# A change to a kernel

A Trainium2 kernel in raw Bass. Each change is traced through the code before it is run; then its result is given, and at the end why.

## The inputs

From the reference program:

~~~python
kernel_name = 'mk_xattn_ffn_d4_seqx_r8_74d624'
~~~

The reference program's inputs, by name, type and shape:

~~~text
x: float32 [64, 128, 128]
ctx_1024: float32 [64, 120, 128]
mask_BxS2_bf0: bool [64, 120]
mask_1x1xSxS2_ik0: int32 [1, 1, 128, 120]
L0_xattn_Wq: float32 [128, 128]
L0_xattn_bq: float32 [128]
L0_xattn_Wk: float32 [128, 128]
L0_xattn_bk: float32 [128]
L0_xattn_Wv: float32 [128, 128]
L0_xattn_bv: float32 [128]
L0_xattn_Wo: float32 [128, 128]
L0_xattn_bo: float32 [128]
L0_ffn_prototypes: float32 [32, 128]
L0_ffn_B: float32 [32, 16, 128]
L0_ffn_A: float32 [32, 128, 16]
L0_ffn_bias: float32 [32, 128]
L0_ffn_temp: float32 []
L1_xattn_wq: float32 [128, 128]
L1_xattn_bq: float32 [128]
L1_xattn_wk: float32 [128, 128]
L1_xattn_bk: float32 [128]
L1_xattn_wv: float32 [128, 128]
L1_xattn_bv: float32 [128]
L1_xattn_wo: float32 [128, 128]
L1_xattn_bo: float32 [128]
L1_ffn_shared_up: float32 [2, 64, 128]
L1_ffn_shared_down: float32 [2, 128, 64]
L1_ffn_routed_up: float32 [16, 64, 128]
L1_ffn_routed_down: float32 [16, 128, 64]
L1_ffn_router_w: float32 [16, 128]
L2_xattn_W_q: float32 [128, 128]
L2_xattn_b_q: float32 [128]
L2_xattn_W_k: float32 [128, 128]
L2_xattn_b_k: float32 [128]
L2_xattn_W_v: float32 [128, 128]
L2_xattn_b_v: float32 [128]
L2_xattn_W_o: float32 [128, 128]
L2_xattn_b_o: float32 [128]
L2_ffn_wg: float32 [128, 8]
L2_ffn_w1: float32 [8, 128, 512]
L2_ffn_b1: float32 [8, 512]
L2_ffn_w2: float32 [8, 512, 128]
L2_ffn_b2: float32 [8, 128]
L3_xattn_Wq: float32 [128, 128]
L3_xattn_Wk: float32 [128, 128]
L3_xattn_Wv: float32 [128, 128]
L3_xattn_Wo: float32 [128, 128]
L3_ffn_ln1_scale: float32 [128]
L3_ffn_ln1_shift: float32 [128]
L3_ffn_wq: float32 [128, 128]
L3_ffn_wk: float32 [128, 128]
L3_ffn_wv: float32 [128, 128]
L3_ffn_wo: float32 [128, 128]
L3_ffn_bo: float32 [128]
L3_ffn_ln2_scale: float32 [128]
L3_ffn_ln2_shift: float32 [128]
L3_ffn_gate_w: float32 [128, 8]
L3_ffn_w1: float32 [8, 128, 256]
L3_ffn_w2: float32 [8, 128, 256]
L3_ffn_w3: float32 [8, 256, 128]
~~~

## The kernel

This version passes the check below. Parts that the changes do not touch are left out, as marked.

~~~python
from contextlib import ExitStack
import concourse.bass as bass
import numpy as np
from concourse import mybir
F32 = mybir.dt.float32
BF16 = mybir.dt.bfloat16
F32R = mybir.dt.float32r
U8 = mybir.dt.uint8
I32 = mybir.dt.int32
ALU = mybir.AluOpType
ACT = mybir.ActivationFunctionType
AX = mybir.AxisListType
P = 128
D = 128
NB = 64
GB = 4
NG = NB // GB
GT = GB * P
NH = 16
HD = D // NH
KC = 120
STRIDE = 4
KCLS = KC // STRIDE
PARTS = 8
# ... lines 25 to 30 stand in the diff
    eng.wait_ge(sem, value)
class Namespace:
    pass
def allocator(nc, stack):
    numbers = []
    def zero_semaphores():
        numbers.sort()
        runs = []
        for n in numbers:
            if runs and runs[-1].stop == n:
                runs[-1] = range(runs[-1].start, n + 1)
            else:
                runs.append(range(n, n + 1))
        for run in runs:
            nc.gpsimd.sem_clear(run)
        nc.all_engine_barrier()
    stack.callback(zero_semaphores)
    def sb(name, shape, dt=F32):
        return stack.enter_context(nc.sbuf_tensor(name, shape, dt))
    def ps(name, shape, dt=F32):
        return stack.enter_context(nc.psum_tensor(name, shape, dt))
    def sem(name):
        handle = stack.enter_context(nc.semaphore(name))
        numbers.append(handle.num)
        return handle
    return sb, ps, sem
# ... lines 57 to 63 left out
def pairs_loop(eng, end, body):
    body(0)
    with eng.Fori(2, end - 1, 2) as g:
        body(g)
class Norm:
    def __init__(self, nc, R, sb, sem, name):
        self.nc, self.R = nc, R
        self.mean = sb(name + "_mean", [P, NB])
        self.rstd = sb(name + "_rstd", [P, NB])
        self.work = sb(name + "_work", [P, 4, NB])
        self.steps = sem(name + "_norm_steps")
        self.var_ready = sem(name + "_var_ready")
        self.std_ready = sem(name + "_std_ready")
    def vector(self, dve):
# ... lines 78 to 81 left out
        v.tensor_tensor(w[:, 1, :], s[:, :, 1], s[:, :, 4], ALU.subtract).then_inc(self.steps, 1)
        v.tensor_tensor(w[:, 2, :], s[:, :, 2], s[:, :, 5], ALU.add).then_inc(self.steps, 1)
        dve.wait_ge(self.steps, 3)
        v.tensor_scalar(self.mean[:], w[:, 0, :], 0.5, None, ALU.mult).then_inc(self.steps, 1)
        v.tensor_tensor(w[:, 3, :], w[:, 1, :], w[:, 1, :], ALU.mult).then_inc(self.steps, 1)
        dve.wait_ge(self.steps, 5)
        v.scalar_tensor_tensor(w[:, 0, :], w[:, 3, :], D / 4.0, w[:, 2, :], ALU.mult, ALU.add).then_inc(self.steps, 1)
        dve.wait_ge(self.steps, 6)
        v.tensor_scalar(w[:, 1, :], w[:, 0, :], 1.0 / D, EPS, ALU.mult, ALU.add).then_inc(self.var_ready, 1)
# ... lines 91 to 96 left out
    def apply(self, dve, g, h):
        for j in range(GB):
            b = g * GB + j
            last = self.nc.vector.tensor_scalar(h[:, j, :], self.R.x[:, b, :],
                                                self.mean[:, bass.ds(b, 1)], self.rstd[:, bass.ds(b, 1)],
                                                ALU.subtract, ALU.mult)
        return last
# ... lines 104 to 107 left out
def residual(nc, R, dve, sem, g, out, done):
    xg = R.x[:, bass.ds(g * GB, GB), :]
    nc.vector.tensor_tensor(xg, xg, out, ALU.add).then_inc(sem, 1)
    dve.wait_ge(sem, done)
    for j in range(GB):
        b = g * GB + j
        nc.vector.bn_stats(R.stats[:, b, :], R.x[:, b, :]).then_inc(R.stats_done, 1)
def load_phase(nc, R, I):
    with ExitStack() as stack:
# ... lines 117 to 122 stand in the diff
                for i in range(4):
                    q = slice(i * NB // 4, (i + 1) * NB // 4)
                    sp.dma_start(R.x[:, q, :], I["x"][:, q, :]).then_inc(x_in[i], 16)
# ... lines 126 to 133 stand in the diff
                    if b % (NB // 4) == 0:
                        dve.wait_ge(x_in[b // (NB // 4)], 16)
                    nc.vector.bn_stats(R.stats[:, b, :], R.x[:, b, :]).then_inc(R.stats_done, 1)
def renorm_phase(nc, R, out):
    view = out.rearrange("b t d -> t b d")
    with ExitStack() as stack:
        sb, ps, sem = allocator(nc, stack)
        norm = Norm(nc, R, sb, sem, "renorm")
        shift = sb("renorm_shift", [P, NB])
        y_ready, shift_ready = sem("y_ready"), sem("shift_ready")
        kept = [sem(f"kept{i}") for i in range(PARTS)]
        with nc.Block() as block:
            @block.sync
            def _(sp):
                for i in range(PARTS):
                    q = slice(i * NB // PARTS, (i + 1) * NB // PARTS)
                    sp.dma_start(view[:, q, :], R.x[:, q, :]).then_inc(kept[i], 16)
                for i in range(PARTS):
                    sp.wait_ge(kept[i], 16)
            @block.scalar
            def _(act):
                norm.scalar(act)
                act.wait_ge(shift_ready, 1)
                for i in range(PARTS):
                    act.wait_ge(kept[i], 16)
                    for b in range(i * NB // PARTS, (i + 1) * NB // PARTS):
                        nc.scalar.activation(R.x[:, b, :], R.x[:, b, :], ACT.Identity, scale=norm.rstd[:, b:b + 1],
                                             bias=shift[:, b:b + 1]).then_inc(y_ready, 1)
            @block.vector
            def _(dve):
                norm.vector(dve)
                nc.vector.scalar_tensor_tensor(shift[:], norm.mean[:], -1.0, norm.rstd[:], ALU.mult,
                                               ALU.mult).then_inc(shift_ready, 1)
                for b in range(NB):
                    dve.wait_ge(y_ready, b + 1)
                    nc.vector.bn_stats(R.stats[:, b, :], R.x[:, b, :]).then_inc(R.stats_done, 1)
def attention_phase(nc, R, I, name, wq, wk, wv, wo, bq=None, bk=None, bv=None, bo=None, hepos=False,
                    own_keys=False, mask=None, causal=None, pad=None, ln=None):
    packed = not hepos
    TR = 3 * 32
# ... lines 174 to 179 left out
    W = 4 * KN
    steps_of = ["ht", "k", "q", "v"] if own_keys else ["k", "ht", "q", "v"]
    slot_of = dict(zip(steps_of, (0, 1, 2, 3) if U == 1 else (0, 4, 8 if mask is not None else 7, 13) if not own_keys else (1, 4, 8, 13)))
    with ExitStack() as stack:
        sb, ps, sem = allocator(nc, stack)
        n_ = lambda s: f"{name}_{s}"
        norm = Norm(nc, R, sb, sem, name)
# ... lines 187 to 193 left out
        H = sb(n_("h"), [P, GB, D])
# ... lines 195 to 203 left out
        slots = sb(n_("slots"), [TR, 4] if packed else [P, 4, STRIDE])
# ... lines 205 to 237 left out
        h_ready, h_used = sem(n_("h_ready")), sem(n_("h_used"))
# ... lines 239 to 248 left out
        rd_ready, ct_ready, o_done, x_added = (sem(n_(s)) for s in ("rd_ready", "ct_ready", "o_done", "x_added"))
# ... lines 250 to 273 left out
        with nc.Block() as block:
# ... lines 275 to 327 left out
                    def pair(g):
                        ctx_load(g + 2, 0)
                        ctx_load(g + 3, 1)
# ... lines 331 to 333 left out
                def pair(g):
                    ctx_load(g + 2, 0)
                    stack_terms(g + 1, 1)
                    ctx_load(g + 3, 1)
                    stack_terms(g + 2, 0)
# ... lines 339 to 604 left out
            def _(pe):
# ... lines 606 to 633 left out
                def scores(g, s, par):
# ... lines 635 to 648 left out
                    if pad is not None:
                        b = g * GB + j
                        rows = padb[0:1, b, :].unsqueeze(1).to_broadcast([1, 4, KC])
# ... lines 652 to 726 left out
def ctx_count(g, par):
    return (g + 2 - par) * 8
# ... lines 729 to 737 stand in the diff
    m, eq, r = scratch
    bc = lambda a: a.unsqueeze(2).to_broadcast([P, NB, E])
    for it in range(k):
        link(v.tensor_reduce(m[:], cur, AX.X, ALU.max))
        link(v.tensor_tensor(eq[:], cur, bc(m[:]), ALU.is_equal))
        link(v.tensor_tensor(eq[:], eq[:], rank[:].unsqueeze(1).to_broadcast([P, NB, E]), ALU.mult))
        link(v.tensor_reduce(r[:], eq[:], AX.X, ALU.max))
        one = each[it] if each is not None else eq[:]
# ... lines 746 to 752 left out
def routing_part(nc, R, I, name, X, kind, wr, loads, extra, splits=()):
    E = X.E
    TOP = {"proto": 2, "shared": 4, "capacity": 2, "swiglu": 2}[kind]
    with ExitStack() as stack:
        sb, ps, sem = allocator(nc, stack)
        n_ = lambda s: f"{name}r_{s}"
# ... lines 759 to 765 stand in the diff
        ex = sb(n_("ex"), [P, NB, E])
        dist = sb(n_("dist"), [P, NB, E])
        TR = [ps(n_(f"tr{i}"), [P, 512]) for i in range(2)]
        LG = [ps(n_(f"lg{i}"), [P, GB, E]) for i in range(2)]
        small_in, big_in = sem(n_("small_in")), sem(n_("big_in"))
        raw = [sb(n_(f"raw{i}"), hi.shape) for i, (_, hi, _) in enumerate(splits)]
        raw_in = [sem(n_(f"raw_in{i}")) for i in range(len(splits))]
        high_ready, low_ready = sem(n_("high_ready")), sem(n_("low_ready"))
        h_ready, tr_ready, hs_ready, lg_ready, l_ready = (sem(n_(s)) for s in
                                                         ("h_ready", "tr_ready", "hs_ready", "lg_ready", "l_ready"))
        ht_in, chain, act_step, pe_step = [sem(n_(f"ht_in{i}")) for i in range(2)], sem(n_("chain")), sem(n_("act_step")), sem(n_("pe_step"))
        act_go, pe_go, scans, x2_ready = (sem(n_(s)) for s in ("act_go", "pe_go", "scans", "x2_ready"))
        if kind == "proto":
# ... lines 779 to 783 left out
            PQ = ps(n_("pq"), [P, E])
        if kind == "swiglu":
            lnc = sb(n_("lnc"), [P, 2])
        if kind == "capacity":
# ... lines 788 to 793 stand in the diff
            CUM = [ps(n_(f"cum{i}"), [P, NB * E]) for i in range(2)]
            TOT = [ps(n_("tot0"), [P, NB * E]), ps(n_("tot1"), [P, NB * E])]
        n_small = 2 + {"proto": 1, "shared": 0, "capacity": 1, "swiglu": 2}[kind]
        with nc.Block() as block:
            @block.sync
            def _(sp):
                sp.dma_start(WR[:], wr).then_inc(small_in, 16)
                sp.dma_start(rank[:], extra["rank"].to_broadcast([P, E])).then_inc(small_in, 16)
                if kind == "proto":
                    sp.dma_start(temp[:, 0:1], extra["temp"].to_broadcast([P, 1])).then_inc(small_in, 16)
                if kind == "swiglu":
                    for c in range(2):
                        sp.dma_start(lnc[:, c:c + 1], extra["ln"][c].rearrange("(p a) -> p a", a=1)).then_inc(small_in, 16)
                if kind == "capacity":
                    sp.dma_start(tri[:], I["tri"]).then_inc(small_in, 16)
                for i, (w, hi, lo) in enumerate(splits):
# ... lines 810 to 815 stand in the diff
                def pair(g):
                    keep(g, 0)
                    keep(g + 1, 1)
                pairs_loop(sp, NG, pair)
                for i in range(2):
                    sp.wait_ge(ht_in[i], 8 * NG)
                sp.wait_ge(big_in, 16 * len(loads))
            @block.gpsimd
            def _(pool):
                for i, (w, hi, lo) in enumerate(splits):
                    pool.wait_ge(high_ready, i + 1)
                    nc.gpsimd.tensor_tensor(lo[:], raw[i][:], hi[:].bitcast(F32), ALU.subtract).then_inc(low_ready, 1)
            @block.tensor
            def _(pe):
# ... lines 830 to 833 left out
                    t.matmul(PQ[:], R.ones[:], protoT2[:], start=True, stop=True).then_inc(pe_step, 1)
                def turn(g, par):
# ... lines 836 to 842 stand in the diff
                    at_least(pe, l_ready, g - 1)
                    for j in range(GB):
# ... lines 845 to 847 left out
                def pair(g):
                    turn(g + 1, 1)
# ... lines 850 to 856 stand in the diff
                if kind == "capacity":
                    for i in range(2):
# ... lines 859 to 862 left out
            @block.scalar
            def _(act):
                a = nc.scalar
                norm.scalar(act)
# ... lines 867 to 873 stand in the diff
                    else:
                        ins = a.activation(HS[par][:], TR[par][:], ACT.Copy)
                    ins.then_inc(hs_ready, 1)
                def lg(g, par):
                    act.wait_ge(lg_ready, g + 1)
                    a.activation(X.logits[:, bass.ds(g * GB, GB), :], LG[par][:], ACT.Copy).then_inc(l_ready, 1)
                hs(0, 0)
                def pair(g):
                    hs(g + 1, 1)
                    lg(g, 0)
                    hs(g + 2, 0)
                    lg(g + 1, 1)
# ... lines 886 to 898 left out
            def _(dve):
                v = nc.vector
                count = [0]
                def link(ins):
                    count[0] += 1
                    ins.then_inc(chain, 1)
                    dve.wait_ge(chain, count[0])
                norm.vector(dve)
                dve.wait_ge(small_in, 16 * n_small)
                if kind == "proto":
                    link(v.tensor_tensor(protoT2[:], WR[:], WR[:], ALU.mult))
                    dve.wait_ge(pe_step, 1)
                    link(v.tensor_copy(psq[:], PQ[:]))
                    link(v.tensor_scalar(temp[:, 1:2], temp[:, 0:1], -1.0, None, ALU.mult))
                    link(v.tensor_tensor(temp[:, 0:1], temp[:, 0:1], temp[:, 1:2], ALU.max))
                    link(v.tensor_scalar(temp[:, 0:1], temp[:, 0:1], 0.1, None, ALU.max))
# ... lines 915 to 920 stand in the diff
                        dve.wait_ge(h_ready, g + 1)
                        at_least(dve, x2_ready, (g - 1) * GB)
                        for j in range(GB):
                            b = g * GB + j
                            v.scalar_tensor_tensor(junk[:, par, j, :], H[par][:, j, :], 1.0, H[par][:, j, :], ALU.mult, ALU.mult,
                                                   accum_out=x2[:, bass.ds(b, 1)]).then_inc(x2_ready, 1)
                def pair(g):
                    ln_group(g, 0)
                    ln_group(g + 1, 1)
# ... lines 930 to 933 left out
                for i, (w, hi, lo) in enumerate(splits):
                    dve.wait_ge(raw_in[i], 16)
                    v.tensor_copy(hi[:], raw[i][:]).then_inc(high_ready, 1)
# ... lines 937 to 940 left out
                dve.wait_ge(l_ready, NG)
# ... lines 942 to 944 left out
                if kind == "proto":
# ... lines 946 to 957 left out
                    v.tensor_tensor(ex[:], dist[:], bc(m[:]), ALU.subtract).then_inc(act_go, 1)
                    dve.wait_ge(act_step, 2)
                else:
                    link(v.tensor_reduce(m[:], L[:], AX.X, ALU.max))
                    v.tensor_tensor(ex[:], L[:], bc(m[:]), ALU.subtract).then_inc(act_go, 1)
# ... lines 963 to 966 left out
                G = X.gates[:]
                if kind == "shared":
                    link(v.tensor_reduce(m[:], ex[:], AX.X, ALU.add))
                    link(v.tensor_tensor(G, G, ex[:], ALU.mult))
                else:
                    link(v.tensor_tensor(G, G, ex[:], ALU.mult))
                    link(v.tensor_reduce(m[:], G, AX.X, ALU.add))
                link(v.reciprocal(r[:], m[:]))
# ... lines 975 to 980 stand in the diff
                        dve.wait_ge(pe_step, i + 1)
                        link(v.tensor_copy(total[i][:], TOT[i][:].rearrange("p (b e) -> p b e", e=E)))
                        for e in range(E):
                            ins = v.tensor_tensor_scan(run[i][:, :, e], ones64[:], total[i][:, :, e], 0.0, ALU.mult,
# ... lines 985 to 991 left out
                        link(v.tensor_tensor(total[i][:], CUM[i][:].rearrange("p (b e) -> p b e", e=E), total[i][:],
                                             ALU.add))
                        if i == 1:
                            link(v.tensor_tensor(total[1][:], total[1][:],
# ... lines 996 to 1003 stand in the diff
    if before_lo is not None:
        before_lo()
    return t.matmul(out, w_hi, a_lo, start=False, stop=stop)
def gated_rows_phase(nc, R, I, name, kind):
    E = 32 if kind == "proto" else 16
    BL = 4 if kind == "proto" else 9
    UNG = 0 if kind == "proto" else 1
    AR = 4 if kind == "proto" else 6
    TERMS = 96 // E
    K3 = TERMS * E
    LAG = 2 if kind == "proto" else 3
    COPY_UNIT, SUM_UNIT, ADD_UNIT = (2, 3, 3) if kind == "proto" else (3, 4, 5)
    with ExitStack() as stack:
        sb, ps, sem = allocator(nc, stack)
        n_ = lambda s: f"{name}_{s}"
        X = Experts(nc, R, sb, sem, name, E)
        HI = {w: sb(n_(w + "hi"), [P, BL * P], F32R) for w in ("up", "down")}
        LO = {w: sb(n_(w + "lo"), [P, BL * P], F32R) for w in ("up", "down")}
        SEL = sb(n_("sel"), [K3, BL - UNG, P], BF16)
        loads = [(SEL[:], I[n_("sel")])]
        if kind == "proto":
            BI = sb(n_("bias"), [K3, D])
            BI3 = [sb(n_(f"bias{i}"), [K3, D], BF16) for i in range(3)]
            loads += [(BI[E * i:E * (i + 1), :], I[n_("bias")]) for i in range(TERMS)]
        extra = {"rank": I[f"rank{E}"], "temp": I["temp"] if kind == "proto" else None}
        splits = [(I[n_(w)], HI[w], LO[w]) for w in ("up", "down")]
# ... lines 1030 to 1034 left out
        XH = [sb(n_(f"xh{i}"), [P, GT], F32R) for i in range(2)]
        XL = [sb(n_(f"xl{i}"), [P, GT], F32R) for i in range(2)]
        A = [sb(n_(f"a{i}"), [P, GT]) for i in range(2)]
        AG = [sb(n_(f"ag{i}"), [P, GT]) for i in range(2)]
        AH = [sb(n_(f"ah{i}"), [P, GT], F32R) for i in range(AR)]
        AL = [sb(n_(f"al{i}"), [P, GT], F32R) for i in range(AR)]
        YS = [sb(n_(f"ys{i}"), [P, GT]) for i in range(2)]
        PU = [ps(n_(f"pu{i}"), [P, 512]) for i in range(2)]
        PG = [ps(n_(f"pg{i}"), [P, 512]) for i in range(2)]
        PO = [ps(n_(f"po{i}"), [P, GT]) for i in range(2)]
        PT3 = ps(n_("pt3"), [K3, GT], BF16)
        PX = ps(n_("px"), [P, GB, D])
        names = ("split", "gs_ready", "gt_psum", "gt_ready", "xh_ready", "xl_ready", "up_ready", "ge_ready", "a_ready",
                 "ag_ready", "hi_ready", "lo_ready", "dn_ready", "ys_ready", "px_ready", "x_added", "zeroed", "bias_split")
        Z = {s: sem(n_(s)) for s in names}
# ... lines 1050 to 1056 left out
        with nc.Block() as block:
            @block.gpsimd
            def _(pool):
                pool.wait_ge(Z["split"], 5)
                if TERMS > 3:
                    pool.wait_ge(Z["zeroed"], 1)
                def stage(g, par):
                    at_least(pool, Z["gt_psum"], g - 1)
                    src = g3[:, bass.ds(g * GB, GB), :, :].rearrange("p b t e -> p b (t e)")
                    nc.gpsimd.tensor_copy(GS[par][:], src).then_inc(Z["gs_ready"], 1)
                def pair(g):
                    stage(g, 0)
                    stage(g + 1, 1)
                pairs_loop(pool, NG, pair)
            @block.vector
            def _(dve):
# ... lines 1073 to 1076 left out
                    v.tensor_copy(XH[par][:], src).then_inc(Z["xh_ready"], 1)
                    dve.wait_ge(Z["xh_ready"], g + 1)
                    v.tensor_tensor(XL[par][:], src, XH[par][:].bitcast(F32), ALU.subtract).then_inc(Z["xl_ready"], 1)
# ... lines 1080 to 1108 left out
                def low(g, c, par):
                    n = g * BL + c
                    q = par * BL + c
                    dve.wait_ge(Z["hi_ready"], n + 1)
                    at_least(dve, Z["dn_ready"], n - AR + 1)
                    v.tensor_tensor(AL[q % AR][:], AG[q % 2][:], AH[q % AR][:].bitcast(F32),
                                    ALU.subtract).then_inc(Z["lo_ready"], 1)
# ... lines 1116 to 1137 left out
                def rows(g, c, par):
                    n = g * BL + c
                    q = par * BL + c
                    act.wait_ge(Z["up_ready"], n + 1)
                    at_least(act, Z["ag_ready"], n - 1)
                    a.activation(A[q % 2][:], PU[q % 2][:], func).then_inc(Z["a_ready"], 1)
                def high(g, c, par):
                    n = g * BL + c
                    q = par * BL + c
                    act.wait_ge(Z["ag_ready"], n + 1)
                    at_least(act, Z["dn_ready"], n - AR + 1)
                    a.activation(AH[q % AR][:], AG[q % 2][:], ACT.Copy).then_inc(Z["hi_ready"], 1)
                def sums(g, par):
                    act.wait_ge(Z["dn_ready"], (g + 1) * BL)
                    at_least(act, Z["px_ready"], g - 1)
                    a.activation(YS[par][:], PO[par][:], ACT.Copy).then_inc(Z["ys_ready"], 1)
# ... lines 1154 to 1204 left out
                def sums_turn(g, par):
                    pe.wait_ge(Z["ys_ready"], g + 1)
                    at_least(pe, Z["x_added"], g)
                    for j in range(GB):
                        last = t.transpose(PX[:, j, :], YS[par][:, j * P:(j + 1) * P], R.ident[:])
                    last.then_inc(Z["px_ready"], 1)
# ... lines 1211 to 1226 left out
def gated_outputs_phase(nc, R, I, name, kind, out=None):
    E = 8
    HB = 4 if kind == "capacity" else 2
    N = E * HB
    two = kind == "swiglu"
    LAG = 3 if two else 2
# ... lines 1233 to 1235 left out
    with ExitStack() as stack:
        sb, ps, sem = allocator(nc, stack)
        n_ = lambda s: f"{name}_{s}"
        X = Experts(nc, R, sb, sem, name, E)
        pieces = [("w1", N * P), ("wd", N * D)] + ([("w2", N * P)] if two else [])
        HI = {w: sb(n_(w + "hi"), [P, cols], F32R) for w, cols in pieces}
        LO = {w: sb(n_(w + "lo"), [P, cols], F32R) for w, cols in pieces}
        SEL = sb(n_("sel"), [K3, E, P], BF16)
        loads = [(SEL[:], I[n_("sel")])]
        if not two:
            B1, B2 = sb(n_("b1"), [P, N]), sb(n_("b2"), [P, E])
            loads += [(B1[:], I[n_("b1")]), (B2[:], I[n_("b2")])]
        extra = {"rank": I["rank8"], "cap": 2 * NB * P // E, "ln": (I["ln2_scale"], I["ln2_shift"]) if two else None}
        splits = [(I[n_(w)], HI[w], LO[w]) for w, _ in pieces]
# ... lines 1250 to 1254 left out
        XH = [sb(n_(f"xh{i}"), [P, GT], F32R) for i in range(2)]
        XL = [sb(n_(f"xl{i}"), [P, GT], F32R) for i in range(2)]
        A = [sb(n_(f"a{i}"), [P, GT]) for i in range(2)]
        AH = [sb(n_(f"ah{i}"), [P, GT], F32R) for i in range(4)]
        AL = [sb(n_(f"al{i}"), [P, GT], F32R) for i in range(4)]
        S = [sb(n_(f"s{i}"), [P, GT]) for i in range(2)] if two else None
        YG = [sb(n_(f"yg{i}"), [P, GT]) for i in range(2)]
        YA = [sb(n_(f"ya{i}"), [P, GT]) for i in range(2)]
        GX = [sb(n_(f"gx{i}"), [P, GT]) for i in range(2)]
        PU = [ps(n_(f"pu{i}"), [P, 512]) for i in range(2)]
        PV = [ps(n_(f"pv{i}"), [P, 512]) for i in range(2)] if two else None
        PY = [ps(n_(f"py{i}"), [P, GT]) for i in range(2)]
        PG = ps(n_("pg"), [P, GT])
        PT = ps(n_("pt"), [P, GB, D])
        Z = {s: sem(n_(s)) for s in ("split", "zeroed", "gs_ready", "gt_psum", "gt_ready", "xh_ready", "xl_ready",
                                     "up_ready", "s_ready", "a_ready", "hi_ready", "lo_ready", "dn_ready", "ge_ready",
                                     "gx_ready", "yg_ready", "ya_ready", "px_ready", "x_added", "presummed")}
# ... lines 1272 to 1280 left out
        with nc.Block() as block:
# ... lines 1282 to 1284 left out
                    def load(g, par):
                        sp.dma_start(KEPT[par][:], view[:, bass.ds(g * GB, GB), :]).then_inc(kept_in[par], 16)
# ... lines 1287 to 1293 left out
                    def pair(g):
                        turn_over(g, 0)
                        turn_over(g + 1, 1)
# ... lines 1297 to 1304 left out
            def _(pool):
# ... lines 1306 to 1310 left out
                def group(g, par, first, last):
                    if not last:
                        stage(g + 1, 1 - par)
                    for e in range(1, E):
                        pool.wait_ge(Z["yg_ready"], g * E + e + 1)
                        if e == 1:
                            at_least(pool, Z["px_ready"], g - 1)
                            ins = v.tensor_tensor(YA[par][:], YG[0][:], YG[1][:], ALU.add)
                        else:
                            pool.wait_ge(Z["ya_ready"], g * ADDS + e - 1)
                            ins = v.tensor_tensor(YA[par][:], YA[par][:], YG[e % 2][:], ALU.add)
# ... lines 1322 to 1329 left out
            def _(dve):
# ... lines 1331 to 1334 left out
                    v.tensor_copy(XH[par][:], src).then_inc(Z["xh_ready"], 1)
                    dve.wait_ge(Z["xh_ready"], g + 1)
                    v.tensor_tensor(XL[par][:], src, XH[par][:].bitcast(F32), ALU.subtract).then_inc(Z["xl_ready"], 1)
# ... lines 1338 to 1342 left out
                    v.tensor_tensor(A[s % 2][:], S[s % 2][:], PV[s % 2][:], ALU.mult).then_inc(Z["a_ready"], 1)
                def high(g, s):
                    n = g * N + s
                    dve.wait_ge(Z["a_ready"], n + 1)
                    at_least(dve, Z["dn_ready"], n - 3)
                    v.tensor_copy(AH[s % 4][:], A[s % 2][:]).then_inc(Z["hi_ready"], 1)
                def low(g, s):
                    n = g * N + s
                    dve.wait_ge(Z["hi_ready"], n + 1)
                    at_least(dve, Z["dn_ready"], n - 3)
                    v.tensor_tensor(AL[s % 4][:], A[s % 2][:], AH[s % 4][:].bitcast(F32),
                                    ALU.subtract).then_inc(Z["lo_ready"], 1)
                def weigh(g, u):
# ... lines 1356 to 1361 left out
                    if two:
                        ins = v.tensor_tensor(YG[e % 2][:], PY[e % 2][:], GX[e % 2][:], ALU.mult)
                    else:
                        ins = v.scalar_tensor_tensor(YG[e % 2][:], PY[e % 2][:], B2[:, e:e + 1], GX[e % 2][:], ALU.add, ALU.mult)
# ... lines 1366 to 1395 left out
                        v.tensor_tensor(KEPT[par][:], KEPT[par][:], PT[:], ALU.add).then_inc(Z["x_added"], 1)
# ... lines 1397 to 1412 left out
                def rows(g, s):
                    n = g * N + s
                    act.wait_ge(Z["up_ready"], n + 1)
                    if two:
                        at_least(act, Z["a_ready"], n - 1)
                        a.activation(S[s % 2][:], PU[s % 2][:], ACT.Silu).then_inc(Z["s_ready"], 1)
                    else:
                        at_least(act, Z["lo_ready"], n - 1)
                        a.activation(A[s % 2][:], PU[s % 2][:], ACT.Gelu, bias=B1[:, s:s + 1]).then_inc(Z["a_ready"], 1)
                def high(g, s):
                    n = g * N + s
                    act.wait_ge(Z["a_ready"], n + 1)
                    at_least(act, Z["dn_ready"], n - 3)
                    a.activation(AH[s % 4][:], A[s % 2][:], ACT.Copy).then_inc(Z["hi_ready"], 1)
# ... lines 1427 to 1454 left out
            def _(pe):
                t = nc.tensor
                def up(g, s, par):
                    n = g * N + s
                    at_least(pe, Z["a_ready"], n - 1)
                    if s == 0:
                        pe.wait_ge(Z["xh_ready"], g + 1)
                        pe.wait_ge(Z["xl_ready"], g + 1)
                    w = slice(s * P, (s + 1) * P)
                    last = three_passes(t, PU[s % 2][:], HI["w1"][:, w], LO["w1"][:, w], XH[par][:], XL[par][:])
                    if two:
                        last = three_passes(t, PV[s % 2][:], HI["w2"][:, w], LO["w2"][:, w], XH[par][:], XL[par][:])
                    last.then_inc(Z["up_ready"], 1)
                def down(g, s, par):
# ... lines 1469 to 1471 left out
                    pe.wait_ge(Z["hi_ready"], n + 1)
# ... lines 1473 to 1477 left out
                    three_passes(t, PY[e % 2][:], HI["wd"][:, w], LO["wd"][:, w], AH[s % 4][:], AL[s % 4][:],
                                 start=(c == 0), stop=(c == HB - 1),
                                 before_lo=lambda: pe.wait_ge(Z["lo_ready"], n + 1)).then_inc(Z["dn_ready"], 1)
# ... lines 1481 to 1486 left out
                def sums_turn(g, par, turned):
                    pe.wait_ge(Z["ya_ready"], (g + 1) * ADDS)
                    pe.wait_ge(Z["gt_ready"], turned)
                    for j in range(GB):
                        last = t.transpose(PT[:, j, :], YA[par][:, j * P:(j + 1) * P], R.ident[:])
                    last.then_inc(Z["px_ready"], 1)
                def group(g, par, first, last):
# ... lines 1494 to 1503 left out
                    if last:
                        for u in range(N - LAG, N):
                            down(g, u, par)
# ... lines 1507 to 1512 stand in the diff
        R = Namespace()
        R.x = sb("x", [P, NB, D])
        R.stats = sb("stats", [P, NB, 6])
        R.ident = sb("ident", [P, P])
        R.ident_bf = sb("ident_bf", [P, P], BF16)
# ... lines 1518 to 1523 stand in the diff
        gated_rows_phase(nc, R, I, "f0", "proto")
        attention_phase(nc, R, I, "a1", I["L1_xattn_wq"], I["L1_xattn_wk"], I["L1_xattn_wv"], I["L1_xattn_wo"],
                        I["L1_xattn_bq"], I["L1_xattn_bk"], I["L1_xattn_bv"], I["L1_xattn_bo"])
# ... lines 1527 to 1533 stand in the diff
        attention_phase(nc, R, I, "s3", I["L3_ffn_wq"], I["L3_ffn_wk"], I["L3_ffn_wv"], I["L3_ffn_wo"],
                        bo=I["L3_ffn_bo"], own_keys=True, causal=I["causal_own"],
                        ln=(I["L3_ffn_ln1_scale"], I["L3_ffn_ln1_shift"]))
        gated_outputs_phase(nc, R, I, "f3", "swiglu", out)
def laid_out(inputs):
# ... lines 1539 to 1572 left out
    up = np.concatenate([a["L1_ffn_shared_up"], a["L1_ffn_routed_up"]])
    down = np.concatenate([a["L1_ffn_shared_down"], a["L1_ffn_routed_down"]])
# ... lines 1575 to 1586 left out
    place = np.arange(P)
# ... lines 1588 to 1599 left out
    for n, e, blocks_, rows in (("f0", 32, 4, 16), ("f1", 16, 8, 64), ("f2", 8, 8, P), ("f3", 8, 8, P)):
# ... lines 1601 to 1605 left out
def kernel(**inputs):
# ... lines 1607 to 1609 left out
    arrays, I = {}, {}
    for name, a in laid_out(inputs).items():
        arrays["in_" + name] = a
        I[name] = nc.dram_tensor("in_" + name, a.shape, mybir.dt.from_np(a.dtype), kind="ExternalInput").ap()
# ... lines 1614 to 1617 left out
~~~

## The check

Each version is built for the chip and then run in the instruction-level simulator with its race detector on. The run must end, and the outputs must be finite and agree with the reference within bounds. A version can fail by a data race, a semaphore race, a deadlock, NaN or inf, wrong values, a read of memory that it has not written, or a refusal by the build. The simulator fills memory that was never written with NaN and refuses most reads of bytes that still belong to an earlier tile.

## Change 1, to the kernel above

~~~diff
--- before.py
+++ after.py
@@ -25,6 +25,9 @@
 EPS = 1e-5
 SCALE = float(HD) ** -0.5
 FAR = -1.0e30
+E2 = 8
+CAP = 2 * NB * P // E2
+AHEAD = 8
 def at_least(eng, sem, value):
     if isinstance(value, int) and value <= 0:
         return
@@ -117,6 +120,7 @@
         sb, ps, sem = allocator(nc, stack)
         x_in = [sem(f"load_x{i}") for i in range(4)]
         const_in = sem("load_const")
+        zero, zeros = sb("load_zero", [P, D]), sem("load_zeros")
         with nc.Block() as block:
             @block.sync
             def _(sp):
@@ -126,8 +130,14 @@
                 sp.dma_start(R.ident[:], I["ident"]).then_inc(const_in, 16)
                 sp.dma_start(R.ident_bf[:], I["ident_bf"]).then_inc(const_in, 16)
                 sp.wait_ge(const_in, 32)
+                sp.wait_ge(zeros, 1)
+                view = R.dispatched[0:E2 * CAP, :].rearrange("(i p r) d -> i p r d", p=P, r=16)
+                for i in range(E2 * CAP // (16 * P)):
+                    sp.dma_start(view[i], zero[:].unsqueeze(1).to_broadcast([P, 16, D])).then_inc(R.dispatch_zeroed, 16)
+                sp.wait_ge(R.dispatch_zeroed, 16 * (E2 * CAP // (16 * P)))
             @block.vector
             def _(dve):
+                nc.vector.memset(zero[:], 0.0).then_inc(zeros, 1)
                 nc.vector.memset(R.ones[:], 1.0)
                 nc.vector.memset(R.ones_bf[:], 1.0)
                 for b in range(NB):
@@ -729,9 +739,16 @@
 def v_broadcast(v):
     return v.rearrange("(a p) -> a p", a=1).to_broadcast([P, D])
 class Experts:
-    def __init__(self, nc, R, sb, sem, name, E):
+    def __init__(self, nc, R, sb, sem, name, E, by_rows=False):
         self.E = E
-        self.ht = sb(name + "_htall", [P, NB * P])
+        self.by_rows = by_rows
+        if by_rows:
+            self.rows = sb(name + "_rows", [P, NB, D])
+            self.slots = sb(name + "_slots", [P, 2, NB])
+            self.kept = sb(name + "_kept", [P, 2, NB])
+            self.weight = sb(name + "_weight", [P, 2, NB])
+        else:
+            self.ht = sb(name + "_htall", [P, NB * P])
         self.logits = sb(name + "_logits", [P, NB, E])
         self.gates = sb(name + "_gates", [P, NB, E])
 def top_choices(nc, v, link, X, cur, scratch, rank, E, k, chosen, each=None):
@@ -759,7 +776,7 @@
         norm = Norm(nc, R, sb, sem, n_("n"))
         WR = sb(n_("wr"), [P, E])
         rank = sb(n_("rank"), [P, E])
-        H = [sb(n_(f"h{i}"), [P, GB, D]) for i in range(2)]
+        H = None if X.by_rows else [sb(n_(f"h{i}"), [P, GB, D]) for i in range(2)]
         HS = [sb(n_(f"hs{i}"), [P, GT]) for i in range(2)]
         m, r = sb(n_("m"), [P, NB]), sb(n_("r"), [P, NB])
         eq = sb(n_("eq"), [P, NB, E])
@@ -788,6 +805,7 @@
             one = [sb(n_(f"one{i}"), [P, NB, E]) for i in range(2)]
             oneb = [sb(n_(f"oneb{i}"), [P, NB, E], BF16) for i in range(2)]
             tri = sb(n_("tri"), [P, P], BF16)
+            first = sb(n_("first"), [P, E])
             total = [sb(n_(f"total{i}"), [P, NB, E]) for i in range(2)]
             run = [sb(n_(f"run{i}"), [P, NB, E]) for i in range(2)]
             ones64 = sb(n_("ones64"), [P, NB])
@@ -810,6 +828,9 @@
                     sp.dma_start(raw[i][:], w).then_inc(raw_in[i], 16)
                 for t, w in loads:
                     sp.dma_start(t, w).then_inc(big_in, 16)
+                if X.by_rows:
+                    sp.wait_ge(big_in, 16 * len(loads))
+                    return
                 def keep(g, par):
                     sp.wait_ge(hs_ready, g + 1)
                     sp.dma_start(X.ht[:, bass.ds(g * GT, GT)], HS[par][:]).then_inc(ht_in[par], 16)
@@ -836,7 +857,8 @@
                     pe.wait_ge(h_ready, g + 1)
                     at_least(pe, hs_ready, g - 1)
                     for j in range(GB):
-                        last = t.transpose(TR[par][:, j * P:(j + 1) * P], H[par][:, j, :], R.ident[:])
+                        h = X.rows[:, g * GB + j, :] if X.by_rows else H[par][:, j, :]
+                        last = t.transpose(TR[par][:, j * P:(j + 1) * P], h, R.ident[:])
                     last.then_inc(tr_ready, 1)
                 def scores(g, par):
                     pe.wait_ge(hs_ready, g + 1)
@@ -850,7 +872,11 @@
                     scores(g, 0)
                     turn(g + 2, 0)
                     scores(g + 1, 1)
-                pairs_loop(pe, NG - 2, pair)
+                if X.by_rows:
+                    for g in range(0, NG - 2, 2):
+                        pair(g)
+                else:
+                    pairs_loop(pe, NG - 2, pair)
                 turn(NG - 1, 1)
                 scores(NG - 2, 0)
                 scores(NG - 1, 1)
@@ -867,7 +893,8 @@
                 act.wait_ge(small_in, 16 * n_small)
                 def hs(g, par):
                     act.wait_ge(tr_ready, g + 1)
-                    at_least(act, ht_in[par], (g - par) * 8)
+                    if not X.by_rows:
+                        at_least(act, ht_in[par], (g - par) * 8)
                     at_least(act, lg_ready, g - 1)
                     if kind == "swiglu":
                         ins = a.activation(HS[par][:], TR[par][:], ACT.Identity, scale=lnc[:, 0:1], bias=lnc[:, 1:2])
@@ -915,6 +942,9 @@
                     link(v.reciprocal(temp[:, 1:2], temp[:, 0:1]))
                     link(v.tensor_scalar(temp[:, 1:2], temp[:, 1:2], -1.0, None, ALU.mult))
                 def ln_group(g, par):
+                    if X.by_rows:
+                        norm.apply(dve, g, X.rows[:, bass.ds(g * GB, GB), :]).then_inc(h_ready, 1)
+                        return
                     at_least(dve, tr_ready, g - 1)
                     norm.apply(dve, g, H[par]).then_inc(h_ready, 1)
                     if kind == "proto":
@@ -975,6 +1005,8 @@
                 link(v.tensor_tensor(G, G, bc(r[:]), ALU.mult))
                 if kind == "capacity":
                     link(v.memset(ones64[:], 1.0))
+                    link(v.tensor_scalar(first[:], rank[:], -float(extra["cap"]), float(E * extra["cap"] - 1), ALU.mult,
+                                         ALU.add))
                     for i in range(2):
                         v.tensor_copy(oneb[i][:], one[i][:]).then_inc(pe_go, 1)
                     for i in range(2):
@@ -996,8 +1028,13 @@
                                                  run[0][:, NB - 1, :].unsqueeze(1).to_broadcast([P, NB, E]), ALU.add))
                         link(v.scalar_tensor_tensor(one[i][:], total[i][:], float(extra["cap"]) + 0.5, one[i][:],
                                                     ALU.is_lt, ALU.mult))
-                    link(v.tensor_tensor(one[0][:], one[0][:], one[1][:], ALU.add))
-                    link(v.tensor_tensor(G, G, one[0][:], ALU.mult))
+                        link(v.tensor_reduce(X.kept[:, i, :], one[i][:], AX.X, ALU.add))
+                        link(v.tensor_tensor(total[i][:], total[i][:], first[:].unsqueeze(1).to_broadcast([P, NB, E]),
+                                             ALU.add))
+                        link(v.tensor_tensor(total[i][:], total[i][:], one[i][:], ALU.mult))
+                        link(v.tensor_reduce(X.slots[:, i, :], total[i][:], AX.X, ALU.add))
+                        link(v.tensor_tensor(one[i][:], one[i][:], G, ALU.mult))
+                        link(v.tensor_reduce(X.weight[:, i, :], one[i][:], AX.X, ALU.add))
 def three_passes(t, out, w_hi, w_lo, a_hi, a_lo, start=True, stop=True, before_lo=None):
     t.matmul(out, w_hi, a_hi, start=start, stop=False)
     t.matmul(out, w_lo, a_hi, start=False, stop=False)
@@ -1507,6 +1544,200 @@
                         sums_turn(g, par, g + 1)
                 gates_turn(0, 0)
                 groups_loop(pe, group)
+def dispatched_experts_phase(nc, R, I, name):
+    E = E2
+    HB = 4
+    TR = 512
+    NT = E * CAP // TR
+    N = NT * HB
+    LAG = 2
+    with ExitStack() as stack:
+        sb, ps, sem = allocator(nc, stack)
+        n_ = lambda s: f"{name}_{s}"
+        X = Experts(nc, R, sb, sem, name, E, by_rows=True)
+        HI = {w: sb(n_(w + "hi"), [P, E * HB * P], F32R) for w in ("w1", "wd")}
+        LO = {w: sb(n_(w + "lo"), [P, E * HB * P], F32R) for w in ("w1", "wd")}
+        B1, B2 = sb(n_("b1"), [P, E * HB]), sb(n_("b2"), [P, E])
+        loads = [(B1[:], I[n_("b1")]), (B2[:], I[n_("b2")])]
+        extra = {"rank": I["rank8"], "cap": CAP}
+        splits = [(I[n_(w)], HI[w], LO[w]) for w in ("w1", "wd")]
+        routing_part(nc, R, I, name, X, "capacity", I[n_("router")], loads, extra, splits)
+        spare_i = sb(n_("spare_i"), [P, 2, NB], I32)
+        spare = sb(n_("spare"), [P, 2, NB])
+        place = sb(n_("place"), [P, 2, NB], I32)
+        source = sb(n_("source"), [P, 2, NB], I32)
+        XR = [sb(n_(f"xr{i}"), [P, 4, D]) for i in range(2)]
+        XH = [sb(n_(f"xh{i}"), [P, TR], F32R) for i in range(2)]
+        XL = [sb(n_(f"xl{i}"), [P, TR], F32R) for i in range(2)]
+        A = [sb(n_(f"a{i}"), [P, TR]) for i in range(2)]
+        AH = [sb(n_(f"ah{i}"), [P, TR], F32R) for i in range(3)]
+        AL = [sb(n_(f"al{i}"), [P, TR], F32R) for i in range(3)]
+        YS = sb(n_("ys"), [P, TR])
+        YO = [sb(n_(f"yo{i}"), [P, 4, D]) for i in range(2)]
+        YG = X.rows
+        PU = [ps(n_(f"pu{i}"), [P, TR]) for i in range(2)]
+        PY = [ps(n_(f"py{i}"), [P, TR]) for i in range(2)]
+        PX = [ps(n_(f"px{i}"), [P, TR]) for i in range(2)]
+        PO = [ps(n_(f"po{i}"), [P, 4, D]) for i in range(2)]
+        spare_ready, index, placed = sem(n_("spare_ready")), sem(n_("index")), sem(n_("placed"))
+        scattered, gathered = R.scattered, R.gathered
+        xr_in, stored = ([sem(n_(f"{s}{i}")) for i in range(2)] for s in ("xr_in", "stored"))
+        Z = {s: sem(n_(s)) for s in ("px_ready", "xh_ready", "xl_ready", "up_ready", "a_ready", "hi_ready", "lo_ready",
+                                     "dn_ready", "ys_ready", "po_ready", "yo_ready", "first_added", "x_added")}
+        tile_of = lambda rows, t: rows[t * TR:(t + 1) * TR, :].rearrange("(p r) d -> p r d", r=4)
+        def unit(n):
+            return n // HB // (NT // E) * HB + n % HB
+        with nc.Block() as block:
+            @block.gpsimd
+            def _(pool):
+                nc.gpsimd.iota(spare_i[:], [[NB * P, 2], [P, NB]], base=E * CAP, channel_multiplier=1).then_inc(spare_ready, 1)
+                pool.wait_ge(placed, 2)
+                pool.wait_ge(R.dispatch_zeroed, 16 * (E * CAP // (16 * P)))
+                for i in range(2):
+                    for b in range(NB):
+                        nc.gpsimd.indirect_dma_start(
+                            out=R.dispatched[:, :], out_offset=bass.IndirectOffsetOnAxis(ap=place[:, i, b:b + 1], axis=0),
+                            in_=X.rows[:, b, :], in_offset=None).then_inc(scattered, 16)
+                for i in range(2):
+                    pool.wait_ge(stored[i], 8 * NT)
+                for b in range(NB):
+                    at_least(pool, Z["x_added"], b - AHEAD + 1)
+                    for i in range(2):
+                        nc.gpsimd.indirect_dma_start(
+                            out=YG[:, 2 * (b % AHEAD) + i, :], out_offset=None, in_=R.expert_rows[:, :],
+                            in_offset=bass.IndirectOffsetOnAxis(ap=source[:, i, b:b + 1], axis=0)).then_inc(gathered[b % AHEAD], 16)
+            @block.sync
+            def _(sp):
+                def load(t):
+                    at_least(sp, Z["px_ready"], t - 1)
+                    sp.dma_start(XR[t % 2][:], tile_of(R.dispatched, t)).then_inc(xr_in[t % 2], 16)
+                sp.wait_ge(scattered, 16 * 2 * NB)
+                load(0)
+                load(1)
+                for t in range(NT):
+                    if t + 2 < NT:
+                        load(t + 2)
+                    sp.wait_ge(Z["yo_ready"], t + 1)
+                    sp.dma_start(tile_of(R.expert_rows, t), YO[t % 2][:]).then_inc(stored[t % 2], 16)
+            @block.vector
+            def _(dve):
+                v = nc.vector
+                def split_low(t):
+                    dve.wait_ge(Z["xh_ready"], t + 1)
+                    v.tensor_tensor(XL[t % 2][:], PX[t % 2][:], XH[t % 2][:].bitcast(F32), ALU.subtract).then_inc(Z["xl_ready"], 1)
+                def high(n):
+                    dve.wait_ge(Z["a_ready"], n + 1)
+                    at_least(dve, Z["dn_ready"], n - 2)
+                    v.tensor_copy(AH[n % 3][:], A[n % 2][:]).then_inc(Z["hi_ready"], 1)
+                def low(n):
+                    dve.wait_ge(Z["hi_ready"], n + 1)
+                    v.tensor_tensor(AL[n % 3][:], A[n % 2][:], AH[n % 3][:].bitcast(F32),
+                                    ALU.subtract).then_inc(Z["lo_ready"], 1)
+                dve.wait_ge(spare_ready, 1)
+                v.tensor_copy(spare[:], spare_i[:]).then_inc(index, 1)
+                dve.wait_ge(index, 1)
+                v.tensor_copy(source[:], X.slots[:]).then_inc(placed, 1)
+                v.tensor_tensor(X.kept[:], X.kept[:], spare[:], ALU.mult).then_inc(index, 1)
+                v.tensor_tensor(spare[:], spare[:], X.slots[:], ALU.add).then_inc(index, 1)
+                dve.wait_ge(index, 3)
+                v.tensor_tensor(place[:], spare[:], X.kept[:], ALU.subtract).then_inc(placed, 1)
+                split_low(0)
+                for n in range(N):
+                    high(n)
+                    low(n)
+                    if n % HB == 2 and n // HB + 1 < NT:
+                        split_low(n // HB + 1)
+                for b in range(NB):
+                    dve.wait_ge(gathered[b % AHEAD], 32 * (b // AHEAD + 1))
+                    x = R.x[:, b, :]
+                    v.scalar_tensor_tensor(x, YG[:, 2 * (b % AHEAD), :], X.weight[:, 0, b:b + 1], x, ALU.mult,
+                                           ALU.add).then_inc(Z["first_added"], 1)
+                    dve.wait_ge(Z["first_added"], b + 1)
+                    v.scalar_tensor_tensor(x, YG[:, 2 * (b % AHEAD) + 1, :], X.weight[:, 1, b:b + 1], x, ALU.mult,
+                                           ALU.add).then_inc(Z["x_added"], 1)
+                    if b > 0:
+                        dve.wait_ge(Z["x_added"], b)
+                        v.bn_stats(R.stats[:, b - 1, :], R.x[:, b - 1, :]).then_inc(R.stats_done, 1)
+                dve.wait_ge(Z["x_added"], NB)
+                v.bn_stats(R.stats[:, NB - 1, :], R.x[:, NB - 1, :]).then_inc(R.stats_done, 1)
+            @block.scalar
+            def _(act):
+                a = nc.scalar
+                def split_high(t):
+                    act.wait_ge(Z["px_ready"], t + 1)
+                    at_least(act, Z["up_ready"], (t - 1) * HB)
+                    a.activation(XH[t % 2][:], PX[t % 2][:], ACT.Copy).then_inc(Z["xh_ready"], 1)
+                def rows(n):
+                    act.wait_ge(Z["up_ready"], n + 1)
+                    at_least(act, Z["lo_ready"], n - 1)
+                    a.activation(A[n % 2][:], PU[n % 2][:], ACT.Gelu, bias=B1[:, unit(n):unit(n) + 1]).then_inc(Z["a_ready"], 1)
+                def sums(t):
+                    e = t // (NT // E)
+                    act.wait_ge(Z["dn_ready"], (t + 1) * HB)
+                    at_least(act, Z["po_ready"], t)
+                    a.activation(YS[:], PY[t % 2][:], ACT.Identity, bias=B2[:, e:e + 1]).then_inc(Z["ys_ready"], 1)
+                def outs(t):
+                    act.wait_ge(Z["po_ready"], t + 1)
+                    at_least(act, stored[t % 2], (t // 2) * 16)
+                    a.activation(YO[t % 2][:], PO[t % 2][:], ACT.Copy).then_inc(Z["yo_ready"], 1)
+                split_high(0)
+                for n in range(N):
+                    t, c = n // HB, n % HB
+                    rows(n)
+                    if c == 1 and t + 1 < NT:
+                        split_high(t + 1)
+                    if c == LAG and t > 0:
+                        sums(t - 1)
+                    if c == 3 and t > 0:
+                        outs(t - 1)
+                sums(NT - 1)
+                outs(NT - 1)
+            @block.tensor
+            def _(pe):
+                t_ = nc.tensor
+                def rows_turn(t):
+                    pe.wait_ge(xr_in[t % 2], 16 * (t // 2 + 1))
+                    at_least(pe, Z["xl_ready"], t - 1)
+                    for j in range(4):
+                        last = t_.transpose(PX[t % 2][:, j * P:(j + 1) * P], XR[t % 2][:, j, :], R.ident[:])
+                    last.then_inc(Z["px_ready"], 1)
+                def weights(n):
+                    return slice(unit(n) * P, (unit(n) + 1) * P)
+                def up(n):
+                    t = n // HB
+                    at_least(pe, Z["a_ready"], n - 1)
+                    pe.wait_ge(Z["xl_ready"], t + 1)
+                    w = weights(n)
+                    three_passes(t_, PU[n % 2][:], HI["w1"][:, w], LO["w1"][:, w], XH[t % 2][:],
+                                 XL[t % 2][:]).then_inc(Z["up_ready"], 1)
+                def down(n):
+                    t, c = n // HB, n % HB
+                    w = weights(n)
+                    pe.wait_ge(Z["hi_ready"], n + 1)
+                    if c == 0:
+                        at_least(pe, Z["ys_ready"], t - 1)
+                    three_passes(t_, PY[t % 2][:], HI["wd"][:, w], LO["wd"][:, w], AH[n % 3][:], AL[n % 3][:],
+                                 start=(c == 0), stop=(c == HB - 1),
+                                 before_lo=lambda: pe.wait_ge(Z["lo_ready"], n + 1)).then_inc(Z["dn_ready"], 1)
+                def sums_turn(t):
+                    pe.wait_ge(Z["ys_ready"], t + 1)
+                    at_least(pe, Z["yo_ready"], t - 1)
+                    for j in range(4):
+                        last = t_.transpose(PO[t % 2][:, j, :], YS[:, j * P:(j + 1) * P], R.ident[:])
+                    last.then_inc(Z["po_ready"], 1)
+                rows_turn(0)
+                for n in range(N):
+                    t, c = n // HB, n % HB
+                    up(n)
+                    if c == 0 and t + 1 < NT:
+                        rows_turn(t + 1)
+                    if n >= LAG:
+                        down(n - LAG)
+                    if c == 3 and t > 0:
+                        sums_turn(t - 1)
+                for n in range(N - LAG, N):
+                    down(n)
+                sums_turn(NT - 1)
 def build(nc, I, out):
     with ExitStack() as stack:
         sb, ps, sem = allocator(nc, stack)
@@ -1518,6 +1749,11 @@
         R.ones = sb("ones", [P, P])
         R.ones_bf = sb("ones_bf", [P, P], BF16)
         R.stats_done = sem("stats_done")
+        R.dispatched = nc.dram_tensor("dispatched", [E2 * CAP + 2 * NB * P, D], F32).ap()
+        R.expert_rows = nc.dram_tensor("expert_rows", [E2 * CAP, D], F32).ap()
+        R.dispatch_zeroed = sem("dispatch_zeroed")
+        R.scattered = sem("scattered")
+        R.gathered = [sem(f"gathered{i}") for i in range(AHEAD)]
         load_phase(nc, R, I)
         attention_phase(nc, R, I, "a0", I["L0_xattn_Wq"], I["L0_xattn_Wk"], I["L0_xattn_Wv"], I["L0_xattn_Wo"],
                         I["L0_xattn_bq"], I["L0_xattn_bk"], I["L0_xattn_bv"], I["L0_xattn_bo"], hepos=True, pad=I["pad"])
@@ -1527,7 +1763,7 @@
         gated_rows_phase(nc, R, I, "f1", "shared")
         attention_phase(nc, R, I, "a2", I["L2_xattn_W_q"], I["L2_xattn_W_k"], I["L2_xattn_W_v"], I["L2_xattn_W_o"],
                         I["L2_xattn_b_q"], I["L2_xattn_b_k"], I["L2_xattn_b_v"], I["L2_xattn_b_o"], mask=I["mask"])
-        gated_outputs_phase(nc, R, I, "f2", "capacity")
+        dispatched_experts_phase(nc, R, I, "f2")
         attention_phase(nc, R, I, "a3", I["L3_xattn_Wq"], I["L3_xattn_Wk"], I["L3_xattn_Wv"], I["L3_xattn_Wo"],
                         causal=I["causal_ctx"])
         renorm_phase(nc, R, out)
~~~

### Trace

1. Hunks in order.
- Constants `E2=8`, `CAP=2*64*128/8=2048`, `AHEAD=8`.
- Load phase: `load_zero` [128,128], sem `load_zeros`, eight DMAs that zero rows 0..16383 of `R.dispatched`, sem `R.dispatch_zeroed`.
- `Experts`: with `by_rows`, `rows`, `slots`, `kept` and `weight` replace `ht`.
- Routing: no `H`; new `first`; early `return` on sync; transposes read `X.rows`; PE pairs unrolled; the `ht_in` wait is dropped; `ln_group` writes `X.rows`; slots, kept flags and weights are computed instead of masked gates.
- New `dispatched_experts_phase`: scatter, 32 tiles of 512 rows, gather. Eight PSUM tensors, about twenty semaphores.
- `build`: two DRAM tensors, ten long-lived semaphores, the phase call swapped.

2. Zeroing. Each DMA covers 16*128=2048 rows, and 16384/2048=8 DMAs. The increments reach 128, and sync waits for 16*8=128. The source is written by the `memset` that increments `zeros`, waited on before the first DMA. `load_zero` is freed only after sync's wait for 128. Unused slots therefore hold 0, not NaN.

3. Removed waits in routing. Sync no longer reads HS, so HS has one reader, `scores`. `hs(g)` still has `at_least(act, lg_ready, g - 1)`: hs(2) needs lg_ready 1, so scores(0) has finished with HS[0]. H had to be protected by `tr_ready`; each group now has its own four blocks of `X.rows`, so no overwrite exists. PE waits `h_ready` g+1 before transposing. The unrolled range 0..12 gives turns 1..14, then `turn(15,1)`, scores 14 and 15: the same trips as `Fori(2, 13, 2)` after body(0). The early return leaves `big_in` waited in full; `small_in` and `raw_in` are waited on by their consumers.

4. Slot arithmetic. `first = -2048*rank + 16383`. The rank table is in left-out lines; `top_choices` takes the maximum of eq*rank, which fits rank = 8-e, giving first = 2048e-1. `total` is compared with cap+0.5, so it counts from 1, and slot = 2048e + count - 1, range 0..16383. For i=1 the addend is `run[0][:, NB - 1, :]`, and the new in-place edits touch `total[0]` and `one[0]`, not `run[0]`. Is G still whole? It is only read: `one*G` summed over E gives the choice's weight, 0 for a dropped one. Every step that this change adds is in `link`, so each read follows its write.

5. Index arithmetic. The iota gives 16384 + 8192i + 128b + p, at most 16384+8192+8064+127=32767 of 32768 rows. `place = spare + slots - kept*spare`: kept gives the slot; dropped gives the unique spare row, since its slot is 0. All values stay far below 2^24, so fp32 is exact. Destination indices are unique, which the Trainium skill's DMA page demands of an indirect scatter. A dropped choice gathers row 0 times weight 0, and row 0 is finite.

6. DVE pair: `X.kept = kept*spare`, then `spare = spare+slots` with no wait between. Is the overwrite of `spare` a hazard? It is write-after-read on one queue. The TensorE and PSUM pages call the queue strict FIFO, and the Vector page says the next op does not start until the pipe empties; its stale case is read-after-write only. The read-after-write here is covered by `wait_ge(index, 1)` and `wait_ge(index, 3)`.

7. Scatter. Pool waits `placed` 2 (source and place both written) and `dispatch_zeroed` 128. 128 DMAs give 2048; sync waits 16*2*64=2048 before load(0). Reaching the total needs every increment. Would a detector see the 128 scatters as overlapping, since `out` names the whole tensor? The rows touched are disjoint; how the detector treats an indirect destination is not printed.

8. Tile input. `load(t)` waits px_ready t-1: load(2) needs 1, so XR[0] is free. PE waits xr_in[t%2] at 16, 32, and so on; load t+2 is issued only after the transposes of t, so counts cannot mix. PX[t%2]: rows_turn(t) waits xl_ready t-1, hence DVE is done, and DVE followed ACT by xh_ready. ACT and DVE never share that bank at once.

9. Rings. XH/XL: split_high(2) waits up_ready 4, all of tile 0; XL follows through xh_ready. PU: up(n) waits a_ready n-1. A: rows(n) waits lo_ready n-1. AH/AL of three: high(3) waits dn_ready 1, i.e. down(0) finished. PY: down(8) waits ys_ready 1. YS: sums(t) waits po_ready t. PO: sums_turn(2) waits yo_ready 1. YO: outs(2) waits stored[0] 16, and store 2 is not issued yet.

10. Deadlock by hand. PE n=0: up(0), rows_turn(1); n=2: down(0); n=5: down(3), so dn_ready 4. ACT n=6: rows(6), sums(0). PE n=7: up(7), down(5), sums_turn(0). ACT n=7: outs(0). Sync sees yo_ready 1, stores 0, then load(3) with px_ready 2. PE n=8: up(8), rows_turn(3) needs that load, already released. DVE at n=2 makes split_low(1), needed by up(4); ACT n=1 made split_high(1) from PE n=0. Middle n=62: down(60) needs ys_ready 14, made by ACT at n=58. Last: down(126), down(127), then sums(31), sums_turn(31), outs(31). No cycle.

11. Weights. NT/E=4, so unit(n)= n//16*4 + n%4: n=127 gives 31, matching expert 7, part 3. B2 uses t//4. Input and output share `(p r)` with r=4, and the j transposes invert each other, so rows return to their slots.

12. Gather. Stored reaches 16*16=256=8*32 for each parity. That chain passes sync's scattered wait, so overwriting `X.rows[:, 0..15, :]` follows all scatter reads. For b=8, x_added 1 is required; `gathered[0]` then goes 32 to 64, and DVE waits 64. Two writes to x are separated by first_added b+1, bn_stats by x_added b. `stats_done` gains 64, as 16 groups of 4.

13. Space. PSUM: routing TR, LG, CUM, TOT make 8 tensors; afterwards PU, PY, PX, PO make 8 of 2 KiB each, a full fit. SBUF: the routing peak loses H, and `rows` equals `ht` at 32 KiB; the later phase is near 172 KiB. F32R operands are written by engines as such, GpSimd touches no PSUM, and DVE takes one PSUM input.

14. Weighing. No certain fault appears. The riskiest access is the gather into `X.rows` over scattered data, closed by `pool.wait_ge(stored[i], 8 * NT)`. What remains is the detector's view of indirect destinations and the unseen rank table. The forecast is that it passes.

Verdict before the run: it passes the check (chance of passing: 71 in 100).

### Result

The version passed the check.

## Why change 1 passed

A near version failed with a semaphore race:

~~~text
SemaphoreRace: DVE (I-15059) waits for semaphore $222 f2_gathered0 >= 32, which can be met by Pool (I-13835) (incremented it to 16), Pool (I-13838) (incremented it to 32) and also by Pool (I-13871) (incremented it to 112), Pool (I-13874) (incremented it to 128): on hardware the wait may pass after either.
~~~

From that version to this one:

~~~diff
--- before.py
+++ after.py
@@ -28,4 +28,5 @@
 E2 = 8
 CAP = 2 * NB * P // E2
+AHEAD = 8
 def at_least(eng, sem, value):
     if isinstance(value, int) and value <= 0:
@@ -1580,5 +1581,5 @@
         PO = [ps(n_(f"po{i}"), [P, 4, D]) for i in range(2)]
         spare_ready, index, placed = sem(n_("spare_ready")), sem(n_("index")), sem(n_("placed"))
-        scattered, gathered = sem(n_("scattered")), [sem(n_(f"gathered{i}")) for i in range(2)]
+        scattered, gathered = R.scattered, R.gathered
         xr_in, stored = ([sem(n_(f"{s}{i}")) for i in range(2)] for s in ("xr_in", "stored"))
         Z = {s: sem(n_(s)) for s in ("px_ready", "xh_ready", "xl_ready", "up_ready", "a_ready", "hi_ready", "lo_ready",
@@ -1601,10 +1602,9 @@
                     pool.wait_ge(stored[i], 8 * NT)
                 for b in range(NB):
-                    if b == 32:
-                        pool.wait_ge(Z["x_added"], 32)
+                    at_least(pool, Z["x_added"], b - AHEAD + 1)
                     for i in range(2):
                         nc.gpsimd.indirect_dma_start(
-                            out=YG[:, 2 * (b % 32) + i, :], out_offset=None, in_=R.expert_rows[:, :],
-                            in_offset=bass.IndirectOffsetOnAxis(ap=source[:, i, b:b + 1], axis=0)).then_inc(gathered[b % 2], 16)
+                            out=YG[:, 2 * (b % AHEAD) + i, :], out_offset=None, in_=R.expert_rows[:, :],
+                            in_offset=bass.IndirectOffsetOnAxis(ap=source[:, i, b:b + 1], axis=0)).then_inc(gathered[b % AHEAD], 16)
             @block.sync
             def _(sp):
@@ -1649,10 +1649,10 @@
                         split_low(n // HB + 1)
                 for b in range(NB):
-                    dve.wait_ge(gathered[b % 2], 32 * (b // 2 + 1))
+                    dve.wait_ge(gathered[b % AHEAD], 32 * (b // AHEAD + 1))
                     x = R.x[:, b, :]
-                    v.scalar_tensor_tensor(x, YG[:, 2 * (b % 32), :], X.weight[:, 0, b:b + 1], x, ALU.mult,
+                    v.scalar_tensor_tensor(x, YG[:, 2 * (b % AHEAD), :], X.weight[:, 0, b:b + 1], x, ALU.mult,
                                            ALU.add).then_inc(Z["first_added"], 1)
                     dve.wait_ge(Z["first_added"], b + 1)
-                    v.scalar_tensor_tensor(x, YG[:, 2 * (b % 32) + 1, :], X.weight[:, 1, b:b + 1], x, ALU.mult,
+                    v.scalar_tensor_tensor(x, YG[:, 2 * (b % AHEAD) + 1, :], X.weight[:, 1, b:b + 1], x, ALU.mult,
                                            ALU.add).then_inc(Z["x_added"], 1)
                     if b > 0:
@@ -1753,4 +1753,6 @@
         R.expert_rows = nc.dram_tensor("expert_rows", [E2 * CAP, D], F32).ap()
         R.dispatch_zeroed = sem("dispatch_zeroed")
+        R.scattered = sem("scattered")
+        R.gathered = [sem(f"gathered{i}") for i in range(AHEAD)]
         load_phase(nc, R, I)
         attention_phase(nc, R, I, "a0", I["L0_xattn_Wq"], I["L0_xattn_Wk"], I["L0_xattn_Wv"], I["L0_xattn_Wo"],
~~~

The easiest break is the gather ring. An indirect DMA's increment arrives in parts from engines that finish independently, so a wait proves its block landed only if every later gather's increment on that semaphore is ordered after the wait or after the increments that the wait counts. This is the Trainium skill's DMA rule of one semaphore per in-flight slot.

In the near version, Pool issued blocks 0 to 31 without a bound, on two semaphores. The message names DVE's wait for `f2_gathered0 >= 32`. Block 0's gathers bring it to 16 and 32. Those reaching 112 and 128 are, by count, block 6's (blocks 2 and 4 account for 48 to 96), and they could also meet the wait.

Here `at_least(pool, Z["x_added"], b - AHEAD + 1)` runs before each block's two gathers, and they use `gathered[b % AHEAD]`. Block 8 needs `x_added` at 1. That means block 0 was added, after DVE's `wait_ge(gathered[b % AHEAD], 32 * (b // AHEAD + 1))` had passed at 32. Only then can `gathered[0]` move towards 64. The two gathers of one block may share a semaphore because the wait asks for both, 32. The same line protects the slots `2 * (b % AHEAD) + i` from being overwritten before they are read.

On a chip. No chip run of this version is shown, and a pass in the simulator leaves that open.

The trace in hindsight. The forecast was right. Step 12 decided it: `x_added` 1 before block 8, then `gathered[0]` from 32 to 64. Step 14 ranked a different access as riskiest, the overwrite of scattered rows closed by the `stored` wait, and passed over the gather counts that failed in the near version.

On step 6, the TensorE and PSUM pages call VectorE's queue strict FIFO. The Vector page also adds that a next op that is not held starts earlier.

Step 4 guessed the rank table, and its loop rested partly on left-out lines. The pass settles that doubt for the check's values, and step 7's doubt about how the detector treats disjoint indirect scatters.

To carry over. When indirect DMAs run ahead of their consumer, count how many can be in flight on each completion semaphore. Check that the issuer waits for the previous round's increments on that semaphore, or for their consumer, before it issues the next round.
